# A change to a kernel

A Trainium2 kernel in raw Bass. Each change is traced through the code before it is run; then its result is given, and at the end why.

## The inputs

The reference program's inputs, by name, type and shape:

~~~text
x: float32 [2, 1024, 256]
ctx_1024: float32 [2, 77, 256]
g_xattn: float32 [2]
g_ffn: float32 [2]
L0_xattn_Wq: float32 [256, 256]
L0_xattn_Wk: float32 [256, 256]
L0_xattn_Wv: float32 [256, 256]
L0_xattn_lambda_q1: float32 [8]
L0_xattn_lambda_q2: float32 [8]
L0_xattn_lambda_k1: float32 [8]
L0_xattn_lambda_k2: float32 [8]
L0_ffn_W1: float32 [256, 64]
L0_ffn_b1: float32 [64]
L0_ffn_W2: float32 [64, 8]
L0_ffn_b2: float32 [8]
L0_ffn_Wa: float32 [8, 256, 1024]
L0_ffn_Wb: float32 [8, 1024, 256]
L1_xattn_Wq: float32 [256, 256]
L1_xattn_bq: float32 [256]
L1_xattn_Wo: float32 [256, 256]
L1_xattn_bo: float32 [256]
L1_ffn_w_gate: int32 [768, 256]
L1_ffn_w_up: int32 [768, 256]
L1_ffn_w_down: int32 [256, 768]
~~~

## The kernel

This version passes the check below. Parts that the changes do not touch are left out, as marked.

~~~python
from contextlib import ExitStack
import concourse.bass as bass
from concourse import mybir
F32 = mybir.dt.float32
F32R = mybir.dt.float32r
I32 = mybir.dt.int32
U32 = mybir.dt.uint32
ALU = mybir.AluOpType
ACT = mybir.ActivationFunctionType
AX_X = mybir.AxisListType.X
P = 128
B, T, D, S = 2, 1024, 256, 77
NT = 512
J = B * T // NT
TT = NT // P
KC = D // P
G = D // 32
HEADS = (32, 16)
NS = tuple(h // G for h in HEADS)
DV = 16
SCALE = (8 ** -0.5, 16 ** -0.5)
LAMBDA_INIT = 0.8
EPS = 1e-5
NZ, TOPK, RH, FF = 8, 3, 64, 1024
FC = FF // P
Z = B * TOPK
HID = 768
HC = HID // P
DEQ = 1.0 / 127.0
ATT0, FFN0, ATT1, FFN1 = range(4)
SMALL = 13
LAG = 2
MIXED = 2 * HC
PARTS = {"turn": (3, KC), "query": (3, KC), "turn_mix": (2, KC), "project": (2, 2)}
LOAD = {"attend": 2, "values": 3, "max": 1, "negmax": 2, "turn": 2, "turn_mix": 2, "project": 3}
ROWS = 96
WIDE = 64
BOTH = (0, 1, 6, 7)
def weave(main, side):
    out = []
    for n, step in enumerate(main):
        out.append(step)
        out += side.get(n, [])
    return out
def spread(side, steps, first, last):
    for i, s in enumerate(steps):
        side.setdefault(first + i * (last - first) // len(steps), []).append(s)
def attention_tile(a, j, side, fillers, left):
    out, gaps = [], {}
    def gap(u):
        gaps.setdefault(u, []).append(len(out))
# ... lines 52 to 65 left out
    at = {}
    for filler, first, last in fillers:
        places = [g for u in range(first, last) for g in gaps[u]]
        for i, step in enumerate(filler):
            at.setdefault(places[i * len(places) // len(filler)], []).append(step)
    whole = list(at.get(0, []))
    for i, step in enumerate(out):
# ... lines 73 to 75 left out
def attention_end(left):
    out = []
    while left:
        done = left.pop(0)
        out += [("values",) + done, ("outputs",) + done]
        if done[2] % 2:
            out.append(("mix", done[0], done[1], done[2] // 2))
    return out
def whole(step):
    return step[0] in PARTS and len(step) == PARTS[step[0]][0]
def parted(steps):
    out = []
    for step in steps:
        out += [step + (i,) for i in range(PARTS[step[0]][1])] if whole(step) else [step]
    return out
def blend(main, items):
    items, out, given = parted(items), [], 0
    total = sum(LOAD.get(step[0], 0) for step in items)
    for n, atom in enumerate(main):
        out += atom
        while items and (given * len(main) < total * (n + 1) or not LOAD.get(items[0][0], 0)):
            given += LOAD.get(items[0][0], 0)
            out.append(items.pop(0))
    return out + items
def gated_atoms(first, last):
    atoms = []
    for s in range(first, last):
        atoms += [[("gated_g", s)], [("gated_u", s), ("gated_mul", s)]]
        if s >= LAG:
            atoms.append([("gated_out", s - LAG)])
            if (s - LAG) % HC == HC - 1:
                atoms[-1] += [("sum", FFN1, (s - LAG) // HC)]
    return atoms
def plan():
    def maxima(a, j, c):
        base = HEADS[a] // KC * c
        groups = ((0, 6), (6, 6), (12, 4)) if a == 0 else ((0, 4), (4, 4))
        return [("max", a, j, t, base + h, n) for t in range(TT) for h, n in groups]
    def norm(stage, j):
        return [("stats", stage, j, t) for t in range(TT)] + [("norm", stage, j)]
    def norm_in(side, at, stage, j, gap, turn_gap):
        for i, step in enumerate(norm(stage, j)):
            side.setdefault(at + i // 2, []).append(step)
        side.setdefault(at + 2 + gap, []).append(("scale", stage, j))
        side.setdefault(at + 2 + gap + turn_gap, []).append(("turn", stage, j))
    def keys(a, first, last):
        return [("keys", a, i) for i in range(first, last)]
    def moves(a, j):
        return [("q_move", a, j, c) for c in range(KC)]
    steps = norm(ATT0, 0) + [("weights_split", 1), ("weights_split", 0)] + norm(ATT0, 1)[:TT]
    steps += [("scale", ATT0, 0), ("keys_ahead",), ("turn", ATT0, 0), ("norm", ATT0, 1)]
    steps += keys(0, 0, 1) + [("heads_first",), ("query", 0, 0)] + moves(0, 0) + [("weights_split", 3), ("small",)]
    steps += [("scale", ATT0, 1)] + keys(0, 1, 3) + [("turn", ATT0, 1)]
    first, second = ([("max", 0, 0, t, 8 * i + 4 * u, 4) for t in range(TT) for u in range(2)] for i in range(2))
    steps += first + [("negpart", 0), ("heads", 0, 0)] + second + [("negpart", 1)]
    left = []
    for j in range(J):
        side = {}
# ... lines 134 to 182 left out
    b1 = per * TOPK
# ... lines 184 to 197 left out
    def at(side, u, *more):
        side.setdefault(u, []).extend(more)
    def behind(side, j, base):
        at(side, base, ("turn_mix", j, 0))
        at(side, base + 1, ("turn_mix", j, 1))
        at(side, base + 2, ("project", j))
        for i, step in enumerate(norm(FFN1, j)):
            at(side, base + 3 + i // 3, step)
        at(side, base + 5, ("scale", FFN1, j))
# ... lines 207 to 253 left out
def slots_of(step):
    kind = step[0]
    if kind in PARTS:
        return [step]
    return [step + (0,)] if kind in ("max", "negmax", "negpart", "route", "keys") else []
def flamingo(nc, x, ctx_t, g_x, g_f, wq0, wk0, wv0, lq1, lq2, lk1, lk2, w1, b1, w2, b2, wa, wb,
             wq1, bq, bq_c, bq_g, wo, bo, wg, wu, wd, ident_in, pick_in, out):
    PLAN = plan()
    order, aux, seen = {}, {}, {}
    home, uses, turn_now, ring = {}, [0, 0, 0, 0], 0, (0, 1, 2)
    lent, last_in = [], {}
    for step in PLAN:
        order[step] = seen.get(step[0], 0)
        seen[step[0]] = order[step] + 1
# ... lines 268 to 272 left out
            ring = (0,)
        elif step == ("gated_g", MIXED):
            ring = (0, 3)
        if step == ("keys_ahead",):
            turn_now = (turn_now + 1) % len(ring)
            home["keys", 0, 0, 0] = (ring[turn_now], uses[ring[turn_now]])
            uses[ring[turn_now]] += 1
            if ring[turn_now] == 2:
                lent.append(("keys", 0, 0, 0))
        for key in slots_of(step):
            aux[key] = len(aux)
            if key in home:
                continue
            turn_now = (turn_now + 1) % len(ring)
            home[key] = (ring[turn_now], uses[ring[turn_now]])
            uses[ring[turn_now]] += 1
# ... lines 289 to 292 left out
    before = {key for step in PLAN[:first_zone] for key in slots_of(step)}
    LENT = [[key for key in lent if key in before], [key for key in lent if key not in before]]
    ctx = ExitStack()
    with ctx:
        top = [16512]
        def at(name, shape, dt, offset):
            return nc.alloc_sbuf_tensor_at(name, shape, dt, offset=offset)
        def place(name, shape, dt):
            n = 4
            for s in shape[1:]:
                n *= s
            t = at(name, shape, dt, top[0])
            top[0] += -(-n // 32) * 32
            return t
        X = place("X", [P, J * TT, D], F32)
        XN = place("XN", [P, TT, D], F32)
        XH = place("XH", [P, J, KC, NT], F32R)
        XL = place("XL", [P, J, KC, NT], F32R)
        QH = place("QH", [P, KC, NT], F32R)
        QL = place("QL", [P, KC, NT], F32R)
        QG = [place(f"QG{i}", [P, G, NT], F32R) for i in range(2)]
# ... lines 314 to 316 left out
        KALL = [KA0, KA1]
        KA = [k[:, 0:B * h * S].rearrange("p (b h n) -> p b h n", b=B, h=h) for k, h in zip(KALL, HEADS)]
        KT1 = place("KT1", [P, G, B * S], F32R)
        VALL = [place(f"V{a}", [P, B * D // DV * (DV + 1) + 32 - DV - 1], F32) for a in range(2)]
        V = [v[:, 0:B * D // DV * (DV + 1)].rearrange("p (b h d) -> p b h d", b=B, h=D // DV) for v in VALL]
        p_at = top[0]
        PB = [place(f"PB{i}", [P, 2, NT], F32) for i in range(2)]
        o_at = top[0]
        O = [place(f"O{i}", [P, 8, TT, 32], F32) for i in range(2)]
        MIX = place("MIX", [P, TT, D], F32)
# ... lines 327 to 331 left out
        SG = [at(f"SG{i}", [P, NT], F32, wq_at + 4096 + 2048 * i) for i in range(2)]
        NM = place("NM", [P, 2, HEADS[0], TT], F32)
        NMT = place("NMT", [P, P], F32R)
        ident = place("ident", [P, P], F32)
        pick = place("pick", [P, sum(NS)], F32)
        BOG = place("BOG", [P, D], F32)
        CF = place("CF", [P, HEADS[0]], F32)
        TG = place("TG", [P, 5], F32)
        GIN = place("GIN", [P, 4], F32)
        LAM2 = place("LAM2", [P, 6], F32)
        BQC = place("BQC", [P, KC], F32)
        BQD = place("BQD", [P, G], F32)
        ST = place("ST", [P, TT, 6], F32)
        MV = place("MV", [P, TT, 2], F32)
        RSTD = place("RSTD", [P, 4, TT], F32)
        AB = place("AB", [P, 2, TT], F32)
        NHALF = place("NHALF", [P, TT], F32)
        RZ = place("RZ", [P, 2, 8, TT], F32)
        POOLED = place("POOLED", [P, KC, J], F32)
        RHID = place("RHID", [RH, 2], F32)
        W1 = place("W1", [P, KC, RH], F32)
        W2 = place("W2", [RH, NZ], F32)
        B1 = place("B1", [RH, 1], F32)
        B2 = place("B2", [P, NZ], F32)
        RT = place("RT", [P, 6, 8], F32)
        RI = place("RI", [P, B, 8], U32)
        WK = place("WK", [P, B, TOPK], F32)
        big = top[0]
        WSA = place("WSA", [P, KC, FF], F32)
        WSB = place("WSB", [P, FC, D], F32)
        split_at = top[0]
        WAH = place("WAH", [P, KC, FF], F32R)
        WAL = place("WAL", [P, KC, FF], F32R)
        WBH = place("WBH", [P, FC, D], F32R)
        WBL = place("WBL", [P, FC, D], F32R)
# ... lines 367 to 370 left out
        WDH = place("WDH", [P, KC, G, 3, 32], F32R)
        WDL = place("WDL", [P, KC, G, 3, 32], F32R)
        WVH = place("WVH", [P, KC, D], F32R)
        WVL = place("WVL", [P, KC, D], F32R)
        CH = place("CH", [P, KC, B * S], F32R)
        CL = place("CL", [P, KC, B * S], F32R)
        CR = place("CR", [P, KC, B * S], F32)
        WOR = place("WOR", [P, KC, D], F32)
        assert top[0] <= pb3_at, top[0]
        top[0] = big
        WKR = place("WKR", [P, KC, D], F32)
        WVR = place("WVR", [P, KC, D], F32)
        WQR = place("WQR", [P, KC, D], F32)
        WQ1R = place("WQ1R", [P, KC, D], F32)
        BQR = place("BQR", [P, D], F32)
        BOR = place("BOR", [P, D], F32)
        LAM = place("LAM", [P, 4, 8], F32)
        pb_at = split_at - 8 * NT
        assert top[0] <= pb_at
        KT = [KT0, KT1]
# ... lines 391 to 393 left out
        WOH = at("WOH", [P, KC, D], F32R, wq_at)
        WOL = at("WOL", [P, KC, D], F32R, wq_at + 2048)
        HH = [at(f"HH{i}", [P, NT], F32R, p_at + 2048 * i) for i in range(2)]
        HL = [at(f"HL{i}", [P, NT], F32R, p_at + 4096 + 2048 * i) for i in range(2)]
        HF = [at(f"HF{i}", [P, NT], F32, ka_at + 4 * (B * HEADS[1] * S + WIDE) + 2048 * i) for i in range(2)]
        top[0] = big
        WI = [place(f"WI{i}", [P, KC * HID], I32) for i in range(2)]
        GH = [at(f"GH{i}", [P, NT], F32R, big + 2048 * i) for i in range(2)]
        GL = [at(f"GL{i}", [P, NT], F32R, big + 2048 * (2 + i)) for i in range(2)]
        GF = [at(f"GF{i}", [P, NT], F32, big + 2048 * (4 + i)) for i in range(2)]
        WGH = place("WGH", [P, KC, HID], F32R)
        WGL = place("WGL", [P, KC, HID], F32R)
        WUH = place("WUH", [P, KC, HID], F32R)
        WUL = place("WUL", [P, KC, HID], F32R)
        WNH = place("WNH", [P, HC, D], F32R)
        WNL = place("WNL", [P, HC, D], F32R)
        assert top[0] <= 229368, top[0]
        SC = ctx.enter_context(nc.psum_tensor("SC", [P, 2, 2, NT], F32))
        PV = ctx.enter_context(nc.psum_tensor("PV", [P, 2, NT], F32))
        AUX = ctx.enter_context(nc.psum_tensor("AUX", [P, 2, NT], F32))
        def sem(name):
            return ctx.enter_context(nc.semaphore(name))
        x_in = [sem(f"x_in{j}") for j in range(J)]
        kv_in, wq0_in, wq1_in, wo_in, small_in = (sem(n) for n in ("kv_in", "wq0_in", "wq1_in", "wo_in", "small_in"))
        const_in, late_in = sem("const_in"), sem("late_in")
        zone_in, ffn_in = sem("zone_in"), [sem(f"ffn_in{i}") for i in range(3)]
        q_moved = [[sem(f"q_moved{i}{c}") for c in range(KC)] for i in range(2)]
        pool_moved = {n: [sem(f"pool_moved{n}{c}") for c in range(KC)] for n in BOTH}
        first_moved = [sem(f"first_moved{i}") for i in range(2)]
        ka_first = sem("ka_first")
        m_moved = [[sem(f"m_moved{i}{g}") for g in range(G)] for i in range(2)]
        stored = sem("stored")
        aux_ready = sem("aux_ready")
        aux_free = [sem(f"aux_free{i}") for i in range(4)]
        split_hi, split_done, split1_done = sem("split_hi"), sem("split_done"), sem("split1_done")
# ... lines 429 to 431 left out
        pool_set, keys_hi, ka_ready = sem("pool_set"), sem("keys_hi"), sem("ka_ready")
        stats_done = sem("stats_done")
        var_ready, rstd_ready, xn_ready = sem("var_ready"), sem("rstd_ready"), sem("xn_ready")
# ... lines 435 to 437 left out
        pv_set, pb_set = sem("pv_set"), sem("pb_set")
# ... lines 439 to 444 left out
        qg_set = [sem(f"qg_set{i}") for i in range(2)]
        dve_step, pool_step = sem("dve_step"), sem("pool_step")
        added = sem("added")
        def filled(eng, key):
            eng.wait_ge(aux_ready, aux[key] + 1)
        def used(eng, key):
            eng.wait_ge(aux_free[home[key][0]], home[key][1] + 1)
        def query_moved(eng, n, c):
            eng.wait_ge(q_moved[n % 2][c], 16 * sum((3 if (m, c) == (0, 0) else 6) if m in BOTH else 12
                                                    for m in range(n % 2, n + 1, 2)))
            if n in BOTH:
                eng.wait_ge(pool_moved[n][c], 16 * (3 if (n, c) == (0, 0) else 6))
            if (n, c) == (0, 0):
                for i in range(2):
                    eng.wait_ge(first_moved[i], 16 * 3)
        def ffn_half(i, h):
            n = KC if i < 2 else HC
            rows = slice(n // 2 * h, n // 2 * (h + 1))
            return (((WGH, WGL), (WUH, WUL), (WNH, WNL))[i],
                    WI[i % 2][:, :].rearrange("p (c n) -> p c n", c=n)[:, rows, :], rows)
        def bank(key):
            n = home[key][0]
            return AUX[:, n, :] if n < 2 else PV[:, 3 - n, :]
        def frees(key):
            return aux_free[home[key][0]]
        units = [HEADS[a] // 2 for a in range(2)]
        def unit(a, j, u):
            return (J * units[0] if a else 0) + units[a] * j + u
        def probs(n):
            return PB[n % 4] if n % 4 < 2 else PB2[0 if n < A0_UNITS else 1][n % 4 - 2]
        def oct_of(a, j, o):
            return unit(a, j, 0) // 4 + o
        A0_UNITS, ALL_UNITS = unit(1, 0, 0), unit(1, J, 0)
        def last_maxima(a, j, low, high):
            return [s + (0,) for s in PLAN if s[0] == "max" and s[1:3] == (a, j) and low <= s[4] < high][-2:]
        PER = 2 * FC
        ZSTEPS, GSTEPS = PER * Z, HC * J
        NORMS = [s for s in PLAN if s[0] == "norm"]
        MIXED_UNITS = unit(1, 2, 0)
        SUMS = (PV[:, 1, :], AUX[:, 1, :])
        def scores(n):
            return SC[:, n % 2 if n < MIXED_UNITS else 0, :, :]
        def gate(s):
            return SC[:, 1 if s < MIXED else s % 2, :, :]
        def zone_end_of(j):
            return PER * (TOPK * (j // 2) + TOPK - 1) + FC * (j % 2 + 1)
        block = ctx.enter_context(nc.Block())
        @block.sync
        def _(sp):
            def chunks(ap):
                return ap.rearrange("(c p) n -> p c n", p=P)
            def move_maxima(queries, a, g, at_g):
                return sp.dma_start(queries[ROWS:ROWS + NS[a], g, :].bitcast(F32),
                                    NMT[at_g:at_g + NS[a] * TT, :].bitcast(F32))
            sp.dma_start(X[:, 0:TT, :], x[0]).then_inc(x_in[0], 16)
            sp.dma_start(WQR[:, :, :], chunks(wq0)).then_inc(wq0_in, 16)
            for dst, src in ((CR, ctx_t), (WKR, wk0), (WVR, wv0)):
                sp.dma_start(dst[:, :, :], chunks(src)).then_inc(kv_in, 16)
            for j in range(1, J):
                sp.dma_start(X[:, TT * j:TT * (j + 1), :], x[j]).then_inc(x_in[j], 16)
            sp.dma_start(WQ1R[:, :, :], chunks(wq1)).then_inc(wq1_in, 16)
            sp.dma_start(WOR[:, :, :], chunks(wo)).then_inc(wo_in, 16)
            sp.dma_start(W1[:, :, :], chunks(w1)).then_inc(wo_in, 16)
            for step in PLAN:
                kind = step[0]
                if kind == "q_move":
                    _, a, j, c = step
                    n = J * a + j
                    if n >= 2:
                        sp.wait_ge(sc_ready, unit((n - 2) // J, (n - 2) % J, 0) + units[(n - 2) // J] * (c + 1) // KC)
                    sp.wait_ge(qh_ready, order["query", a, j, c] + 1)
                    for r in range(0, 4, 2 if n in BOTH else 1):
                        moved = first_moved[0] if (n, c, r) == (0, 0, 0) else q_moved[n % 2][c]
# ... lines 518 to 555 left out
                elif kind == "ffn_load":
# ... lines 557 to 560 left out
                    dst = WI[i % 2][:, :].rearrange("p (c n) -> p c n", c=HC if i == 2 else KC)
                    sp.dma_start(dst, chunks((wg, wu, wd)[i])).then_inc(ffn_in[i], 16)
                elif kind == "sum" and step[1] == FFN1:
                    j = step[2]
# ... lines 565 to 568 left out
            sp.wait_ge(stored, 16 * 2 * J)
        @block.gpsimd
        def _(pool):
            def spread_row(ap):
                return ap.rearrange("(a n) -> a n", a=1).to_broadcast([P, ap.shape[0]])
            small = [
                (GIN[:, 0:2], spread_row(g_x)), (GIN[:, 2:4], spread_row(g_f)),
                (LAM[:, 0, :], spread_row(lq1)), (LAM[:, 1, :], spread_row(lq2)),
                (LAM[:, 2, :], spread_row(lk1)), (LAM[:, 3, :], spread_row(lk2)),
                (BOR[:, :], spread_row(bo)), (BQR[:, :], spread_row(bq)), (B2[:, :], spread_row(b2)),
                (W2[:, :], w2), (B1[:, :], b1.rearrange("(p a) -> p a", a=1)),
                (BQC[:, :], bq_c), (BQD[0:ROWS, :], bq_g),
            ]
            assert len(small) == SMALL
            def lo_part(dst, raw, hi):
                return pool.tensor_tensor(dst, raw, hi.bitcast(F32), ALU.subtract)
            pool.memset(NHALF[:, :], -0.5).then_inc(pool_set, 1)
# ... lines 586 to 591 left out
            for i, kt in enumerate(KT):
                if i:
                    pool.wait_ge(pool_set, 5 + i)
                pool.memset(kt[ROWS:P, :, :].bitcast(F32), 1.0).then_inc(pool_set, 1)
            pool.wait_ge(pool_set, 7)
            pool.memset(QG[1][ROWS:P, :, :].bitcast(F32), 0.0).then_inc(qg_set[1], 1)
            pool.wait_ge(qg_set[1], 1)
            chain = 0
            for step in PLAN:
                kind = step[0]
                if kind == "norm":
# ... lines 603 to 606 left out
                    pool.wait_ge(pool_step, chain)
                    pool.tensor_tensor(RSTD[:, 3, :], RSTD[:, 2, :], RSTD[:, 1, :], ALU.mult).then_inc(rstd_ready, 1)
                elif kind == "residual":
                    j = step[1]
# ... lines 611 to 636 left out
                elif kind == "weights_split" and step[1] == 2:
                    pool.wait_ge(split_hi, 5)
                    lo_part(WQ1L[:, :, :], WQ1R[:, :, :], WQ1H[:, :, :]).then_inc(split1_done, 1)
                    pool.wait_ge(split_hi, 6)
                    for c in range(KC):
                        lo_part(WDL[:, c, :, :, :],
                                WQ1R[:, c, :].rearrange("p (g r) -> p g r", r=32).unsqueeze(2).to_broadcast([P, G, 3, 32]),
                                WDH[:, c, :, :, :]).then_inc(split1_done, 1)
                elif kind == "weights_split" and step[1] == 0:
                    pool.wait_ge(rstd_ready, 1)
                    for buffer in PB + PB2[0]:
                        pool.memset(buffer[64:P, :, :], 0.0).then_inc(pb_set, 1)
                    pool.wait_ge(pb_set, 4)
                elif kind == "small":
                    for dst, src in small:
                        pool.dma_start(dst, src).then_inc(small_in, 16)
                elif kind == "zone_end":
                    pool.wait_ge(rstd_ready, sum(NORMS.index(s) < NORMS.index(("norm", ATT1, 3)) for s in NORMS))
                    pool.wait_ge(hl_ready, ZSTEPS)
                    pool.memset(PB2[1][1][64:P, :, :], 0.0).then_inc(pb_set, 1)
# ... lines 657 to 697 left out
        def _(act):
            copy, ident_f = ACT.Copy, ACT.Identity
            def dup_hi(raw):
                act.activation(WDH[:, :, :, :, :].rearrange("p c g q r -> p (c g) q r"),
                               raw[:, :, :].rearrange("p c (g r) -> p (c g) r", r=32).unsqueeze(2)
                               .to_broadcast([P, KC * G, 3, 32]), copy).then_inc(split_hi, 1)
            for dst, src in ((ident, ident_in), (pick, pick_in)):
                act.dma_start(dst[:, :], src).then_inc(const_in, 16)
            for step in PLAN:
                kind = step[0]
                if kind == "weights_split" and step[1] == 0:
                    act.wait_ge(wq0_in, 16)
                    act.activation(WQ0H[:, :, :], WQR[:, :, :], copy).then_inc(split_hi, 1)
                elif kind == "weights_split" and step[1] == 2:
                    act.wait_ge(wq1_in, 16)
                    act.activation(WQ1H[:, :, :], WQ1R[:, :, :], copy).then_inc(split_hi, 1)
                    filled(act, ("keys", 0, 4, 0))
                    dup_hi(WQ1R)
                elif kind == "weights_split" and step[1] == 1:
                    act.wait_ge(kv_in, 48)
                    act.activation(CH[:, :, :], CR[:, :, :], copy).then_inc(split_hi, 1)
                    dup_hi(WKR)
                    act.activation(WVH[:, :, :], WVR[:, :, :], copy).then_inc(split_hi, 1)
                elif kind == "turn":
                    _, stage, j, c = step
                    filled(act, step)
                    pooled = {"accum_out": POOLED[:, c, j:j + 1]} if stage == FFN0 else {}
                    act.activation(XH[:, j, c, :], bank(step), copy, **pooled).then_inc(hi_ready, 1)
                elif kind == "scale":
                    _, stage, j = step
                    n = order[step]
                    act.wait_ge(rstd_ready, n + 1)
                    if n:
                        filled(act, ("turn",) + NORMS[n - 1][1:] + (KC - 1,))
# ... lines 732 to 734 left out
                elif kind == "keys" and step[2] < 3:
                    _, a, i = step
                    key = step + (0,)
                    groups = range(3 * i, min(3 * i + 3, G))
                    filled(act, key)
                    if a == 0:
                        act.activation(KT[0][0:ROWS, groups[0]:groups[-1] + 1, :],
                                       bank(key)[0:ROWS, 0:len(groups) * B * S].rearrange("p (g n) -> p g n", n=B * S),
                                       copy).then_inc(keys_hi, 1)
                        continue
                    for g in groups:
                        at_g = (g - 3 * i) * B * S
                        ins = act.activation(KT[1][0:ROWS, g, :], bank(key)[0:ROWS, at_g:at_g + B * S],
                                             ident_f, bias=BQD[0:ROWS, g:g + 1])
                    ins.then_inc(keys_hi, 1)
                elif kind == "coefficients":
                    act.wait_ge(small_in, 16 * SMALL)
                    act.activation(TG[:, 0:4], GIN[:, :], ACT.Tanh).then_inc(gates_done, 1)
                    act.wait_ge(lam_sum, 1)
                    act.activation(LAM2[:, 2:4], LAM2[:, 0:2], ACT.Exp).then_inc(lam_exp, 1)
# ... lines 755 to 841 left out
                elif kind == "gated_u":
# ... lines 843 to 850 left out
                    if s < GSTEPS:
# ... lines 852 to 854 left out
                        else:
                            filled(act, ("query", 1, J - 1, KC - 1))
                        act.activation(SG[s % 2][:, :], gate(s)[:, 0, :], ACT.Tanh, scale=0.5 * DEQ).then_inc(tanh_done, 1)
        @block.vector
        def _(dve):
            chain = [0]
            dve.memset(PV[:, :, :], 0.0).then_inc(pv_set, 1)
            dve.memset(QG[0][ROWS:P, :, :].bitcast(F32), 0.0).then_inc(qg_set[0], 1)
            def link(ins):
                chain[0] += 1
                ins.then_inc(dve_step, 1)
                dve.wait_ge(dve_step, chain[0])
            def lo_part(dst, raw, hi):
                return dve.tensor_tensor(dst, raw, hi.bitcast(F32), ALU.subtract)
            def dup_lo(raw):
                for c in range(KC):
                    ins = lo_part(WDL[:, c, :, :, :],
                                  raw[:, c, :].rearrange("p (g r) -> p g r", r=32).unsqueeze(2).to_broadcast([P, G, 3, 32]),
                                  WDH[:, c, :, :, :])
                return ins
# ... lines 875 to 888 left out
            def keys_by_head(a, b, groups, ready):
                if groups.start == 0 and b == 0:
                    dve.memset(KALL[a][:, B * HEADS[a] * S:B * HEADS[a] * S + WIDE].bitcast(F32), 0.0)
                for s in range(NS[a]):
                    dst = KA[a][:, b, :, :].rearrange("p (g s) n -> p g s n", s=NS[a])[:, groups, s, :]
                    col = s + (NS[0] if a else 0)
                    ins = dve.tensor_scalar(dst, KT[a][:, groups, b * S:(b + 1) * S].bitcast(F32),
                                            pick[:, col:col + 1], None, ALU.mult)
                ins.then_inc(ready, 1)
            for step in PLAN:
                kind = step[0]
                if kind == "weights_split" and step[1] == 0:
                    dve.wait_ge(split_hi, 4)
                    lo_part(WQ0L[:, :, :], WQR[:, :, :], WQ0H[:, :, :]).then_inc(split_done, 1)
                elif kind == "weights_split" and step[1] == 1:
                    dve.wait_ge(split_hi, 1)
                    lo_part(CL[:, :, :], CR[:, :, :], CH[:, :, :])
                    dve.wait_ge(split_hi, 2)
                    dup_lo(WKR).then_inc(split_done, 1)
                elif kind == "weights_split" and step[1] == 3:
                    dve.wait_ge(split_hi, 3)
                    lo_part(WVL[:, :, :], WVR[:, :, :], WVH[:, :, :]).then_inc(split_done, 1)
                elif kind == "stats":
                    _, stage, j, t = step
# ... lines 913 to 937 left out
                elif kind == "turn":
                    _, stage, j, c = step
                    dve.wait_ge(hi_ready, order[step] + 1)
                    lo_part(XL[:, j, c, :], bank(step), XH[:, j, c, :]).then_inc(frees(step), 1)
                elif kind == "keys" and step[2] < 3:
                    _, a, i = step
                    low = slice(64, ROWS)
                    key = step + (0,)
                    groups = range(3 * i, min(3 * i + 3, G))
                    dve.wait_ge(keys_hi, 3 * a + i + 1)
                    if a == 0:
                        kt = KT[0][low, groups[0]:groups[-1] + 1, :]
                        ins = lo_part(kt, bank(key)[low, 0:len(groups) * B * S].rearrange("p (g n) -> p g n", n=B * S), kt)
                    else:
                        for g in groups:
                            kt = KT[1][low, g, :]
                            at_g = (g - 3 * i) * B * S
                            ins = dve.scalar_tensor_tensor(kt, bank(key)[low, at_g:at_g + B * S], BQD[low, g:g + 1],
                                                           kt.bitcast(F32), ALU.add, ALU.subtract)
                    ins.then_inc(frees(key), 1)
                elif kind == "keys":
                    _, a, i = step
                    key = step + (0,)
                    if i == 3:
                        dve.wait_ge(pool_set, 7)
                        if a == 1:
                            dve.wait_ge(small_in, 16 * SMALL)
                    filled(dve, key)
                    v = V[a][0:S, i - 3, :, 0:DV]
# ... lines 967 to 974 left out
                elif kind == "heads":
# ... lines 976 to 980 left out
                        dve.wait_ge(pool_set, 7)
                    else:
                        dve.wait_ge(sc_ready, A0_UNITS)
                    keys_by_head(a, b, slice(3 if (a, b) == (0, 0) else 0, G), ka_ready)
                elif kind == "heads_first":
                    used(dve, ("keys", 0, 0, 0))
                    dve.wait_ge(const_in, 32)
                    dve.wait_ge(pool_set, 7)
                    keys_by_head(0, 0, slice(0, 3), ka_first)
                elif kind == "query":
                    _, a, j, c = step
                    dve.wait_ge(qh_ready, order[step] + 1)
# ... lines 993 to 1114 left out
        def _(pe):
            def fill(key):
                n, earlier = home[key]
                if earlier:
                    pe.wait_ge(aux_free[n], earlier)
                if key == LENT[0][0]:
                    pe.wait_ge(pv_set, 1)
                if key == LENT[1][0]:
                    pe.wait_ge(act_done, ZSTEPS)
                if n == 3 and not earlier:
                    pe.wait_ge(pv_out, ALL_UNITS // 2)
                return bank(key)
            def product(ps, terms, start=True, stop=True):
                passes = [p for lh, ll, rh, rl in terms for p in ((lh, rh), (lh, rl), (ll, rh))]
                for i, (lhs, rhs) in enumerate(passes):
                    ins = pe.matmul(ps, lhs, rhs, start=start and i == 0, stop=stop and i == len(passes) - 1)
                return ins
            def group_keys(ps, i, g):
                terms = [(WDH[:, c, g, :, :].rearrange("p q r -> p (q r)"), WDL[:, c, g, :, :].rearrange("p q r -> p (q r)"),
                          CH[:, c, :], CL[:, c, :]) for c in range(KC)]
                return product(ps[0:ROWS, (g - 3 * i) * B * S:(g - 3 * i + 1) * B * S], terms)
            def turn_maxima(ps, maxima):
                rows = maxima.shape[1] * TT
                return pe.transpose(ps[0:rows, 0:P], maxima.rearrange("p h t -> p (h t)"), ident[:, :])
# ... lines 1139 to 1156 left out
            def token_sums(ps, i, hi, lo, wh, wl, first, last):
                for t in (2 * i, 2 * i + 1):
                    block = slice(P * t, P * (t + 1))
                    for n, (lhs, rhs) in enumerate(((hi, wh), (hi, wl), (lo, wh))):
                        ins = pe.matmul(ps[:, D * (t % 2):D * (t % 2 + 1)], lhs[:, block], rhs,
                                        start=first and t == 2 * i and n == 0, stop=last and t == 2 * i + 1 and n == 2)
                return ins
            def zone_out(s):
                z, nt, f = s // PER, s % PER // FC, s % FC
                pe.wait_ge(hl_ready, s + 1)
                first, last = z % TOPK == 0 and f == 0, z % TOPK == TOPK - 1 and f == FC - 1
                if first and z:
                    pe.wait_ge(ys_ready, 2 * (nt + 1))
                for i in range(2):
                    ins = token_sums(SC[:, nt, i, :], i, HH[s % 2], HL[s % 2], WBH[:, f, :], WBL[:, f, :], first, last)
                ins.then_inc(y_done, 1)
# ... lines 1173 to 1188 left out
            for step in PLAN:
                kind = step[0]
                if kind == "turn":
                    _, stage, j, c = step
                    ps = fill(step)
                    for t in range(TT):
                        if c == 0:
                            pe.wait_ge(xn_ready, TT * order["norm", stage, j] + t + 1)
                        ins = pe.transpose(ps[:, P * t:P * (t + 1)], XN[:, t, P * c:P * (c + 1)], ident[:, :])
                    ins.then_inc(aux_ready, 1)
                elif kind == "keys_ahead":
                    pe.wait_ge(split_done, 1)
                    group_keys(fill(("keys", 0, 0, 0)), 0, 0)
                elif kind == "keys":
                    _, a, i = step
                    if i == 0 and a == 1:
                        pe.wait_ge(split1_done, 3)
                    if i == 3 and a == 0:
                        pe.wait_ge(split_done, 3)
                    ps = bank(step + (0,)) if (a, i) == (0, 0) else fill(step + (0,))
                    if i < 3:
                        for g in range(1 if (a, i) == (0, 0) else 3 * i, min(3 * i + 3, G)):
                            ins = group_keys(ps, i, g)
                    else:
                        vh, vl = (WVH, WVL) if a == 0 else (WQ1H, WQ1L)
                        cols = slice((i - 3) * S, (i - 2) * S)
# ... lines 1215 to 1357 left out
def kernel(**inputs):
# ... lines 1359 to 1362 left out
    shape = x.shape
# ... lines 1364 to 1371 left out
    bq = np.asarray(inputs["L1_xattn_bq"])
    arrays = {
# ... lines 1374 to 1383 left out
        "bq_c": bq.reshape(KC, P).T, "bq_g": np.tile(bq.reshape(G, 32).T, (3, 1)),
# ... lines 1385 to 1391 left out
    for name, a in arrays.items():
        a = np.ascontiguousarray(a)
        fed[f"in_{name}"] = a
        args.append(nc.dram_tensor(f"in_{name}", a.shape, mybir.dt.from_np(a.dtype), kind="ExternalInput").ap())
    args.append(nc.dram_tensor("out_x", tiles.shape, F32, kind="ExternalOutput").ap())
# ... lines 1397 to 1401 left out
~~~

## The check

Each version is built for the chip and then run in the instruction-level simulator with its race detector on. The run must end, and the outputs must be finite and agree with the reference within bounds. A version can fail by a data race, a semaphore race, a deadlock, NaN or inf, wrong values, a read of memory that it has not written, or a refusal by the build. The simulator fills memory that was never written with NaN and refuses most reads of bytes that still belong to an earlier tile. The race detector takes semaphore waits and drains, with what follows from them, as order. Queue order serves between TensorE's matmuls and transposes, except in the row-tile case below; on another engine it does not order a compute instruction's write after an earlier compute instruction's read, whatever the distance. It also counts as data races, when nothing orders them, two engines on one PSUM bank and 32-partition quadrant, reads included; two matmuls from different row tiles of one tiling mode into one bank and quadrant; and two Pool instructions in which different Q7 cores both read or both write the same 16 partitions, the cores being counted from each operand's start partition. A wait on an engine's compute instruction covers its earlier compute instructions. Most reads of SBUF or PSUM bytes last written under another tensor's name are refused, padding included.

## Change 1, to the kernel above

~~~diff
--- before.py
+++ after.py
@@ -31,6 +31,7 @@
 SMALL = 13
 LAG = 2
 MIXED = 2 * HC
+KEYS = ((0, 2), (2, 5), (5, 8))
 PARTS = {"turn": (3, KC), "query": (3, KC), "turn_mix": (2, KC), "project": (2, 2)}
 LOAD = {"attend": 2, "values": 3, "max": 1, "negmax": 2, "turn": 2, "turn_mix": 2, "project": 3}
 ROWS = 96
@@ -122,12 +123,11 @@
         return [("keys", a, i) for i in range(first, last)]
     def moves(a, j):
         return [("q_move", a, j, c) for c in range(KC)]
-    steps = norm(ATT0, 0) + [("weights_split", 1), ("weights_split", 0)] + norm(ATT0, 1)[:TT]
-    steps += [("scale", ATT0, 0), ("keys_ahead",), ("turn", ATT0, 0), ("norm", ATT0, 1)]
-    steps += keys(0, 0, 1) + [("heads_first",), ("query", 0, 0)] + moves(0, 0) + [("weights_split", 3), ("small",)]
-    steps += [("scale", ATT0, 1)] + keys(0, 1, 3) + [("turn", ATT0, 1)]
+    steps = norm(ATT0, 0) + [("weights_split", 0), ("weights_split", 1), ("scale", ATT0, 0), ("turn", ATT0, 0)]
+    steps += norm(ATT0, 1)[:TT] + keys(0, 0, 1) + [("heads_first",), ("query", 0, 0, 0), ("q_move", 0, 0, 0)]
+    steps += [("norm", ATT0, 1), ("query", 0, 0, 1), ("q_move", 0, 0, 1), ("clear",)] + keys(0, 1, 3) + [("scale", ATT0, 1)]
     first, second = ([("max", 0, 0, t, 8 * i + 4 * u, 4) for t in range(TT) for u in range(2)] for i in range(2))
-    steps += first + [("negpart", 0), ("heads", 0, 0)] + second + [("negpart", 1)]
+    steps += first + [("negpart", 0), ("weights_split", 3), ("heads", 0, 0), ("turn", ATT0, 1)] + second + [("negpart", 1)]
     left = []
     for j in range(J):
         side = {}
@@ -273,16 +273,8 @@
             ring = (0,)
         elif step == ("gated_g", MIXED):
             ring = (0, 3)
-        if step == ("keys_ahead",):
-            turn_now = (turn_now + 1) % len(ring)
-            home["keys", 0, 0, 0] = (ring[turn_now], uses[ring[turn_now]])
-            uses[ring[turn_now]] += 1
-            if ring[turn_now] == 2:
-                lent.append(("keys", 0, 0, 0))
         for key in slots_of(step):
             aux[key] = len(aux)
-            if key in home:
-                continue
             turn_now = (turn_now + 1) % len(ring)
             home[key] = (ring[turn_now], uses[ring[turn_now]])
             uses[ring[turn_now]] += 1
@@ -420,7 +412,7 @@
         q_moved = [[sem(f"q_moved{i}{c}") for c in range(KC)] for i in range(2)]
         pool_moved = {n: [sem(f"pool_moved{n}{c}") for c in range(KC)] for n in BOTH}
         first_moved = [sem(f"first_moved{i}") for i in range(2)]
-        ka_first = sem("ka_first")
+        ka_first, wv_in = sem("ka_first"), sem("wv_in")
         m_moved = [[sem(f"m_moved{i}{g}") for g in range(G)] for i in range(2)]
         stored = sem("stored")
         aux_ready = sem("aux_ready")
@@ -493,18 +485,32 @@
         def _(sp):
             def chunks(ap):
                 return ap.rearrange("(c p) n -> p c n", p=P)
+            def spread_row(ap):
+                return ap.rearrange("(a n) -> a n", a=1).to_broadcast([P, ap.shape[0]])
+            small = [
+                (GIN[:, 0:2], spread_row(g_x)), (GIN[:, 2:4], spread_row(g_f)),
+                (LAM[:, 0, :], spread_row(lq1)), (LAM[:, 1, :], spread_row(lq2)),
+                (LAM[:, 2, :], spread_row(lk1)), (LAM[:, 3, :], spread_row(lk2)),
+                (BOR[:, :], spread_row(bo)), (BQR[:, :], spread_row(bq)), (B2[:, :], spread_row(b2)),
+                (W2[:, :], w2), (B1[:, :], b1.rearrange("(p a) -> p a", a=1)),
+                (BQC[:, :], bq_c), (BQD[0:ROWS, :], bq_g),
+            ]
+            assert len(small) == SMALL
             def move_maxima(queries, a, g, at_g):
                 return sp.dma_start(queries[ROWS:ROWS + NS[a], g, :].bitcast(F32),
                                     NMT[at_g:at_g + NS[a] * TT, :].bitcast(F32))
             sp.dma_start(X[:, 0:TT, :], x[0]).then_inc(x_in[0], 16)
             sp.dma_start(WQR[:, :, :], chunks(wq0)).then_inc(wq0_in, 16)
-            for dst, src in ((CR, ctx_t), (WKR, wk0), (WVR, wv0)):
+            for dst, src in ((CR, ctx_t), (WKR, wk0)):
                 sp.dma_start(dst[:, :, :], chunks(src)).then_inc(kv_in, 16)
+            sp.dma_start(WVR[:, :, :], chunks(wv0)).then_inc(wv_in, 16)
             for j in range(1, J):
                 sp.dma_start(X[:, TT * j:TT * (j + 1), :], x[j]).then_inc(x_in[j], 16)
             sp.dma_start(WQ1R[:, :, :], chunks(wq1)).then_inc(wq1_in, 16)
             sp.dma_start(WOR[:, :, :], chunks(wo)).then_inc(wo_in, 16)
             sp.dma_start(W1[:, :, :], chunks(w1)).then_inc(wo_in, 16)
+            for dst, src in small:
+                sp.dma_start(dst, src).then_inc(small_in, 16)
             for step in PLAN:
                 kind = step[0]
                 if kind == "q_move":
@@ -569,17 +575,6 @@
             sp.wait_ge(stored, 16 * 2 * J)
         @block.gpsimd
         def _(pool):
-            def spread_row(ap):
-                return ap.rearrange("(a n) -> a n", a=1).to_broadcast([P, ap.shape[0]])
-            small = [
-                (GIN[:, 0:2], spread_row(g_x)), (GIN[:, 2:4], spread_row(g_f)),
-                (LAM[:, 0, :], spread_row(lq1)), (LAM[:, 1, :], spread_row(lq2)),
-                (LAM[:, 2, :], spread_row(lk1)), (LAM[:, 3, :], spread_row(lk2)),
-                (BOR[:, :], spread_row(bo)), (BQR[:, :], spread_row(bq)), (B2[:, :], spread_row(b2)),
-                (W2[:, :], w2), (B1[:, :], b1.rearrange("(p a) -> p a", a=1)),
-                (BQC[:, :], bq_c), (BQD[0:ROWS, :], bq_g),
-            ]
-            assert len(small) == SMALL
             def lo_part(dst, raw, hi):
                 return pool.tensor_tensor(dst, raw, hi.bitcast(F32), ALU.subtract)
             pool.memset(NHALF[:, :], -0.5).then_inc(pool_set, 1)
@@ -594,8 +589,6 @@
                     pool.wait_ge(pool_set, 5 + i)
                 pool.memset(kt[ROWS:P, :, :].bitcast(F32), 1.0).then_inc(pool_set, 1)
             pool.wait_ge(pool_set, 7)
-            pool.memset(QG[1][ROWS:P, :, :].bitcast(F32), 0.0).then_inc(qg_set[1], 1)
-            pool.wait_ge(qg_set[1], 1)
             chain = 0
             for step in PLAN:
                 kind = step[0]
@@ -644,12 +637,15 @@
                                 WDH[:, c, :, :, :]).then_inc(split1_done, 1)
                 elif kind == "weights_split" and step[1] == 0:
                     pool.wait_ge(rstd_ready, 1)
+                    for queries, cleared in zip(QG, qg_set):
+                        pool.memset(queries[ROWS:P, :, :].bitcast(F32), 0.0).then_inc(cleared, 1)
+                    for cleared in qg_set:
+                        pool.wait_ge(cleared, 1)
+                elif kind == "clear":
+                    pool.wait_ge(rstd_ready, 2)
                     for buffer in PB + PB2[0]:
                         pool.memset(buffer[64:P, :, :], 0.0).then_inc(pb_set, 1)
                     pool.wait_ge(pb_set, 4)
-                elif kind == "small":
-                    for dst, src in small:
-                        pool.dma_start(dst, src).then_inc(small_in, 16)
                 elif kind == "zone_end":
                     pool.wait_ge(rstd_ready, sum(NORMS.index(s) < NORMS.index(("norm", ATT1, 3)) for s in NORMS))
                     pool.wait_ge(hl_ready, ZSTEPS)
@@ -714,9 +710,11 @@
                     filled(act, ("keys", 0, 4, 0))
                     dup_hi(WQ1R)
                 elif kind == "weights_split" and step[1] == 1:
-                    act.wait_ge(kv_in, 48)
+                    act.wait_ge(kv_in, 32)
                     act.activation(CH[:, :, :], CR[:, :, :], copy).then_inc(split_hi, 1)
                     dup_hi(WKR)
+                elif kind == "weights_split" and step[1] == 3:
+                    act.wait_ge(wv_in, 16)
                     act.activation(WVH[:, :, :], WVR[:, :, :], copy).then_inc(split_hi, 1)
                 elif kind == "turn":
                     _, stage, j, c = step
@@ -735,7 +733,7 @@
                 elif kind == "keys" and step[2] < 3:
                     _, a, i = step
                     key = step + (0,)
-                    groups = range(3 * i, min(3 * i + 3, G))
+                    groups = range(*KEYS[i])
                     filled(act, key)
                     if a == 0:
                         act.activation(KT[0][0:ROWS, groups[0]:groups[-1] + 1, :],
@@ -743,7 +741,7 @@
                                        copy).then_inc(keys_hi, 1)
                         continue
                     for g in groups:
-                        at_g = (g - 3 * i) * B * S
+                        at_g = (g - KEYS[i][0]) * B * S
                         ins = act.activation(KT[1][0:ROWS, g, :], bank(key)[0:ROWS, at_g:at_g + B * S],
                                              ident_f, bias=BQD[0:ROWS, g:g + 1])
                     ins.then_inc(keys_hi, 1)
@@ -859,7 +857,6 @@
         def _(dve):
             chain = [0]
             dve.memset(PV[:, :, :], 0.0).then_inc(pv_set, 1)
-            dve.memset(QG[0][ROWS:P, :, :].bitcast(F32), 0.0).then_inc(qg_set[0], 1)
             def link(ins):
                 chain[0] += 1
                 ins.then_inc(dve_step, 1)
@@ -898,15 +895,15 @@
             for step in PLAN:
                 kind = step[0]
                 if kind == "weights_split" and step[1] == 0:
-                    dve.wait_ge(split_hi, 4)
+                    dve.wait_ge(split_hi, 1)
                     lo_part(WQ0L[:, :, :], WQR[:, :, :], WQ0H[:, :, :]).then_inc(split_done, 1)
                 elif kind == "weights_split" and step[1] == 1:
-                    dve.wait_ge(split_hi, 1)
+                    dve.wait_ge(split_hi, 2)
                     lo_part(CL[:, :, :], CR[:, :, :], CH[:, :, :])
-                    dve.wait_ge(split_hi, 2)
+                    dve.wait_ge(split_hi, 3)
                     dup_lo(WKR).then_inc(split_done, 1)
                 elif kind == "weights_split" and step[1] == 3:
-                    dve.wait_ge(split_hi, 3)
+                    dve.wait_ge(split_hi, 4)
                     lo_part(WVL[:, :, :], WVR[:, :, :], WVH[:, :, :]).then_inc(split_done, 1)
                 elif kind == "stats":
                     _, stage, j, t = step
@@ -943,7 +940,7 @@
                     _, a, i = step
                     low = slice(64, ROWS)
                     key = step + (0,)
-                    groups = range(3 * i, min(3 * i + 3, G))
+                    groups = range(*KEYS[i])
                     dve.wait_ge(keys_hi, 3 * a + i + 1)
                     if a == 0:
                         kt = KT[0][low, groups[0]:groups[-1] + 1, :]
@@ -951,7 +948,7 @@
                     else:
                         for g in groups:
                             kt = KT[1][low, g, :]
-                            at_g = (g - 3 * i) * B * S
+                            at_g = (g - KEYS[i][0]) * B * S
                             ins = dve.scalar_tensor_tensor(kt, bank(key)[low, at_g:at_g + B * S], BQD[low, g:g + 1],
                                                            kt.bitcast(F32), ALU.add, ALU.subtract)
                     ins.then_inc(frees(key), 1)
@@ -981,12 +978,12 @@
                         dve.wait_ge(pool_set, 7)
                     else:
                         dve.wait_ge(sc_ready, A0_UNITS)
-                    keys_by_head(a, b, slice(3 if (a, b) == (0, 0) else 0, G), ka_ready)
+                    keys_by_head(a, b, slice(2 if (a, b) == (0, 0) else 0, G), ka_ready)
                 elif kind == "heads_first":
                     used(dve, ("keys", 0, 0, 0))
                     dve.wait_ge(const_in, 32)
                     dve.wait_ge(pool_set, 7)
-                    keys_by_head(0, 0, slice(0, 3), ka_first)
+                    keys_by_head(0, 0, slice(0, 2), ka_first)
                 elif kind == "query":
                     _, a, j, c = step
                     dve.wait_ge(qh_ready, order[step] + 1)
@@ -1129,10 +1126,6 @@
                 for i, (lhs, rhs) in enumerate(passes):
                     ins = pe.matmul(ps, lhs, rhs, start=start and i == 0, stop=stop and i == len(passes) - 1)
                 return ins
-            def group_keys(ps, i, g):
-                terms = [(WDH[:, c, g, :, :].rearrange("p q r -> p (q r)"), WDL[:, c, g, :, :].rearrange("p q r -> p (q r)"),
-                          CH[:, c, :], CL[:, c, :]) for c in range(KC)]
-                return product(ps[0:ROWS, (g - 3 * i) * B * S:(g - 3 * i + 1) * B * S], terms)
             def turn_maxima(ps, maxima):
                 rows = maxima.shape[1] * TT
                 return pe.transpose(ps[0:rows, 0:P], maxima.rearrange("p h t -> p (h t)"), ident[:, :])
@@ -1196,19 +1189,21 @@
                             pe.wait_ge(xn_ready, TT * order["norm", stage, j] + t + 1)
                         ins = pe.transpose(ps[:, P * t:P * (t + 1)], XN[:, t, P * c:P * (c + 1)], ident[:, :])
                     ins.then_inc(aux_ready, 1)
-                elif kind == "keys_ahead":
-                    pe.wait_ge(split_done, 1)
-                    group_keys(fill(("keys", 0, 0, 0)), 0, 0)
                 elif kind == "keys":
                     _, a, i = step
-                    if i == 0 and a == 1:
-                        pe.wait_ge(split1_done, 3)
+                    if i == 0:
+                        if a == 0:
+                            pe.wait_ge(split_done, 2)
+                        else:
+                            pe.wait_ge(split1_done, 3)
                     if i == 3 and a == 0:
                         pe.wait_ge(split_done, 3)
-                    ps = bank(step + (0,)) if (a, i) == (0, 0) else fill(step + (0,))
+                    ps = fill(step + (0,))
                     if i < 3:
-                        for g in range(1 if (a, i) == (0, 0) else 3 * i, min(3 * i + 3, G)):
-                            ins = group_keys(ps, i, g)
+                        for g in range(*KEYS[i]):
+                            terms = [(WDH[:, c, g, :, :].rearrange("p q r -> p (q r)"), WDL[:, c, g, :, :].rearrange("p q r -> p (q r)"),
+                                      CH[:, c, :], CL[:, c, :]) for c in range(KC)]
+                            ins = product(ps[0:ROWS, (g - KEYS[i][0]) * B * S:(g - KEYS[i][0] + 1) * B * S], terms)
                     else:
                         vh, vl = (WVH, WVL) if a == 0 else (WQ1H, WQ1L)
                         cols = slice((i - 3) * S, (i - 2) * S)
~~~

### Trace

1. Hunks in order.
 - `KEYS = ((0, 2), (2, 5), (5, 8))` replaces key groups 3,3,2 with 2,3,3.
 - The plan preamble is reordered. `keys_ahead` and `small` go, `clear` is new, `query`/`q_move` are given per part, and `weights_split 3` and `turn ATT0 1` move later.
 - The home assignment drops the `keys_ahead` special case.
 - `wv_in` is new, and WVR leaves `kv_in`.
 - The 13 small DMAs move from Pool to SP.
 - Both QG clears go to Pool at `weights_split 0`, and the PB clears go to `clear`.
 - ACT copies WVH at split 3, and DVE `split_hi` thresholds are renumbered.
 - ACT, DVE and PE key loops use KEYS.
 - `keys_by_head` slices become 0:2 and 2:G.
 - `group_keys` is inlined, and the PE waits change.

2. Split counts. ACT now increments `split_hi` thus: split 0 gives 1 (WQ0H); split 1 gives 2 (CH) and 3 (WDH); split 3 gives 4 (WVH); split 2 gives 5 and 6. DVE waits 1 for WQ0L, 2 for CL, 3 for WDL and 4 for WVL, each matching its producer. Pool waits 5 and 6 for WQ1H and WDH, which holds if split 2 follows split 3 in the plan. Split 3 is in the preamble and split 2 is not, so it comes later. All the increments come from one engine.

3. Does `split_done` still mean what PE needs? DVE gives 1 after WQ0L, 2 after WDL and 3 after WVL. Keys (0,0) waits 2, and DVE had waited `split_hi` 3 by then, so CH, CL, WDH and WDL are all covered. Queries come after keys on PE, so WQ0H and WQ0L are covered by that same wait. `keys` with i=3 waits 3, after WVH and WVL. The line `pe.wait_ge(split_done, 2)` closes this.

4. DMA counts. `kv_in` now receives 2 × 16 = 32, and ACT waits 32. `wv_in` receives 16, and ACT waits 16 before reading WVR. DVE reads WVR after `split_hi` 4, so after `wv_in`. Whether an unseen line still waits `kv_in` 48 is not printed.

5. Small DMAs on SP. There are 13 × 16 = 208 increments, and the waits are `16 * SMALL`. There is no cast and no accumulate, so the SP queue is allowed. BQR, BOR and LAM lie behind WQ1R in the first `big` layout, with `top[0] <= pb_at` keeping them off whatever sits at `pb_at`. WQR, WKR and WVR are separate places. No earlier writer of these bytes is visible. The names are the same for readers, and `spread_row` and `small` are defined inside the SP function before use.

6. Homes and banks. The ring is (0, 1, 2) and `turn_now` starts at 0. Turn c0 gets 1, turn c1 gets 2, keys 0 gets 0, query c0 gets 1, query c1 gets 2, keys 1 gets 0, keys 2 gets 1.
 - `aux[key]` numbering follows plan order, and PE increments in plan order, so `filled` matches.
 - Turn c1 uses home 2, which is PV[:, 1, :]. It is presumably the first lent key, for which `fill` waits `pv_set` 1 after the DVE memset. The lines that append to `lent` are left out.
 - Query c0 needs `aux_free[1]` ≥ 1, from DVE turn c0, which is earlier on DVE. Query c1 needs turn c1. Keys 1 needs keys 0 freed, which DVE does before `heads_first`. There is no cycle.

7. Key groups in a bank. Three groups take 3 × 154 = 462 columns, under 512. For i=1, g=2..4, offsets are 0, 154 and 308; for i=2, g=5..7, the same. PE, ACT and DVE all subtract `KEYS[i][0]`. Each group's `product` starts and finishes before the next in the same bank, and the Trainium skill's PSUM page says a new start clears only bits and not data, so finished groups survive. ACT reads `len(groups) * B * S` columns: 308 for i=0, all written.

8. Per-head keys. `heads_first` waits `used(keys 0 0 0)`, so groups 0 and 1 of KT0 have both the hi part and the lo subtraction done. Slice 0:2 matches. `heads (0,0)` takes 2:8, after keys 1 and 2 on DVE; its wait lines are partly left out, but any wait on keys 2's free covers keys 1 on that engine.

9. Do the first maxima read only groups 0 and 1? `8 * i + 4 * u` with i=0 gives heads 0–3 and 4–7. HEADS[0]/G = 4 heads per group, so these are groups 0 and 1. With i=1 heads 8–15 are groups 2 and 3, after `heads` in the plan. Formerly `ka_first` covered group 2 too. If PE's left-out wait switches to `ka_ready` at head 8, nothing is missed; if it switches at head 12, the first step with head 8 would read group 2 early. The line is not printed, and the plan has the split at 8 in both versions.

10. QG clears. Pool at `weights_split 0` first waits `rstd_ready` 1, covering its own full-partition write, which matters because the memsets start at partition 96 and count cores from there. Two memsets on different buffers use the same cores for the same partitions. Both `qg_set` waits follow before another Pool instruction. The removed DVE memset gave QG[0] early; is a reader now ahead of the clear? `query_moved` waits `pool_moved[n][c]` for n=0 and n=1, and Pool issues those DMAs after its `qg_set` waits, so a PE reader of rows 96–127 through that helper is ordered. DMAs of rows 0–95 touch other partitions.

11. With the QG[1] clear gone from before the loop, `pool.wait_ge(pool_set, 7)` still separates the KT memsets at 96 from the norm work.

12. `clear`. Pool waits `rstd_ready` 2, and `norm ATT0 1` precedes it in the plan, so Pool has issued that increment. The memsets start at partition 64; the wait covers the preceding full-width Pool instruction, and `pb_set` 4 is waited after. PB readers count on `pb_set`, whose total of 4 is unchanged before `zone_end`. No other engine needs a branch for `clear`, and `slots_of` returns nothing for it.

13. Deadlock around the moved norm. Pool reaches `q_move (0,0,0)`, needing query c0 high (and perhaps low) parts. PE makes query c0 from turn ATT0 0 and WQ0, and DVE handles query c0 before `norm ATT0 1`. So Pool is released, then does norm 1, then `q_move` c1. Even if DVE's norm waited on Pool's RSTD, Pool would need only earlier DVE work. ACT's `scale ATT0 1` waits the second rstd and turn ATT0 0 c1, both earlier. Explicit `("query", 0, 0, 0)` has length 4, so `whole` is false and it is not parted again.

14. Later turn ATT0 1. XN for j=1 is written by `scale`, after the c1 transpose of j=0; the turn now follows `heads`, still before the loop. NORMS order is unchanged, so `xn_ready` thresholds hold.

15. Weighing. No certain fault appears in printed lines. The riskiest access is PE's read of group 2 of KA for head 8, closed only by the plan's split at head 8 and an unseen wait; next is QG[0] rows 96–127, closed by `pool.wait_ge(cleared, 1)` before the Pool moves. The forecast is a pass, with a data race as the main alternative.

Verdict before the run: it passes the check (chance of passing: 75 in 100).

### Result

The version passed the check. It also gave the right result on a Trainium2 chip.

## Why change 1 passed

A near version failed with a data race:

~~~text
RaceCondition: Serialization hazard (Pool instruction with Q7 core 4 writing SBUF partitions 64-79 then Pool instruction with Q7 core 0 writing SBUF partitions 64-79): the earlier instruction is Pool instruction #24 and engine Pool is only synchronized with Pool instructions through #23 when the current instruction issues; two Q7 cores both reading, or both writing, the same 16 SBUF partitions at the same time can corrupt data and hang the Pool engine (seen on trn2 hardware). Make the Pool engine wait for the earlier instruction's completion before it issues the current one.
Earlier instruction:
[cut]
~~~

From that version to this one:

~~~diff
--- before.py
+++ after.py
@@ -643,4 +643,5 @@
                         pool.wait_ge(cleared, 1)
                 elif kind == "clear":
+                    pool.wait_ge(rstd_ready, 2)
                     for buffer in PB + PB2[0]:
                         pool.memset(buffer[64:P, :, :], 0.0).then_inc(pb_set, 1)
~~~

The place most easily broken is the `clear` step on Pool. In the kernel before, the PB memsets stood under `weights_split 0`, where the last norm on Pool was `norm ATT0 0`, and `pool.wait_ge(rstd_ready, 1)` covered it. The new plan puts `("norm", ATT0, 1)` between that step and `("clear",)`. Its last printed Pool instruction writes `RSTD[:, 3, :]` from partition 0, so core 4 has partitions 64-79. The first memset of `buffer[64:P, :, :]` starts at 64, so core 0 has them.

The near version lacks only `pool.wait_ge(rstd_ready, 2)` there. Its message reports that pair of cores on 64-79, with Pool known complete only through #23 and #24 outstanding. #24 is likely the RSTD multiply: it follows `pool.wait_ge(pool_step, chain)`, and its own increment is the second on `rstd_ready`. The message as shown does not name either instruction.

The rule comes from the message: where two different Q7 cores both read, or both write, the same 16 partitions, Pool must wait for the earlier instruction's completion before it issues the current one. The GPSIMD page likewise says that consecutive Pool instructions are no barrier between cores. The four memsets share one start partition, and `pool.wait_ge(pb_set, 4)` closes them off from later Pool work.

The trace in hindsight. Step 12 decided it: it places `norm ATT0 1` ahead of `clear`, notes the start at partition 64, and lets the `rstd_ready` 2 wait cover the full-width instruction. The near run supports this.

Step 15 nevertheless ranks "PE's read of group 2 of KA for head 8" as riskiest and leaves out the Pool pair.

One false detail: step 5 says "in the first `big` layout", but WQ1R, BQR and LAM are in the second; the first after `big = top[0]` holds WSA and WSB.

Steps 4, 6, 8, 9 and 10 rest partly on left-out lines (other `kv_in` waits, the `lent` list, the heads wait, PE's key wait, the Pool moves and the QG rows). The pass settles these for the simulator; the correct chip output shows no harm in that run.

To carry over. When Pool work moves to a later step, find the Pool instructions that now precede it and that Pool does not yet know complete; if one of them and the moved work both read or both write the same 16 partitions from different start partitions, check that the completion wait covers that instruction and not only the old predecessor.
